# Forward stage: size of the first normalisation batch and the order of transpose jobs in the TensorE drain

A Trainium2 kernel in raw Bass, reviewed for correctness before it was run.

## The reference

~~~python
import numpy as np
import jax
import jax.numpy as jnp
def _softmax(x, axis=-1):
    return jax.nn.softmax(x, axis=axis)
def _gelu(x):
    return jax.nn.gelu(x, approximate=True)
def _silu(x):
    return jax.nn.silu(x)
def _sigmoid(x):
    return jax.nn.sigmoid(x)
def _layernorm(x, axis=-1, eps=1e-05):
    m = jnp.mean(x, axis=axis, keepdims=True)
    v = jnp.var(x, axis=axis, keepdims=True)
    return (x - m) / jnp.sqrt(v + eps)
def _scatter_add(tgt, idx, src, axis=0):
    return tgt.at[idx].add(src)
def _segment_sum(src, seg, n):
    return jax.ops.segment_sum(src, seg, n)
kernel_name = 'mk_conv_preact_d2_conv_nhwc64_r2_83c83b'
def setup_inputs(seed: int=0):
    np.random.seed(seed)
    _w = jnp.asarray
    def _rec_inputs():
        import jax
        import jax.numpy as jnp
        _gk = jax.random.key(seed)
        x = -0.0003929 + 0.9999 * jax.random.normal(jax.random.fold_in(_gk, 1), (32, 64, 32, 32), jnp.float32)
        return x
    x = _rec_inputs()
    def _L0_conv_setup():
        import jax, jax.numpy as jnp
        import numpy as np
        B, C, H, W = (32, 64, 32, 32)
        WS, SHIFT, HEADS = (8, 4, 4)
        HID = 4 * C
        META_H = 128
        TOK = WS * WS
        NW = H // WS * (W // WS)
        DH = C // HEADS
        def _rel_coords_log():
            idx = np.arange(WS)
            ch, cw = np.meshgrid(idx, idx, indexing='ij')
            coords = np.stack([ch, cw], 0).reshape(2, -1)
            rel = coords[:, :, None] - coords[:, None, :]
            rel = rel.transpose(1, 2, 0).reshape(-1, 2).astype(np.float32)
            return np.sign(rel) * np.log1p(np.abs(rel))
        def _attention_mask():
            m = np.zeros((H, W), np.float32)
            cnt = 0
            for hs in (slice(0, -WS), slice(-WS, -SHIFT), slice(-SHIFT, None)):
                for ws_ in (slice(0, -WS), slice(-WS, -SHIFT), slice(-SHIFT, None)):
                    m[hs, ws_] = cnt
                    cnt += 1
            mw = m.reshape(H // WS, WS, W // WS, WS).transpose(0, 2, 1, 3).reshape(-1, TOK)
            am = mw[:, None, :] - mw[:, :, None]
            return np.where(am != 0, -100.0, 0.0).astype(np.float32)
        _REL = jnp.asarray(_rel_coords_log())
        _MASK = jnp.asarray(_attention_mask())
        def _layer_norm(t, g, b, eps=1e-05):
            mu = t.mean(-1, keepdims=True)
            var = ((t - mu) ** 2).mean(-1, keepdims=True)
            return (t - mu) * jax.lax.rsqrt(var + eps) * g + b
        def _forward(x, qkv_w, qkv_b, proj_w, proj_b, meta_w1, meta_b1, meta_w2, meta_b2, tau, ln1_g, ln1_b, ln2_g, ln2_b, ffn_w1, ffn_b1, ffn_w2, ffn_b2):
            xs = jnp.roll(x, shift=(-SHIFT, -SHIFT), axis=(2, 3))
            xw = xs.transpose(0, 2, 3, 1).reshape(B, H // WS, WS, W // WS, WS, C)
            xw = xw.transpose(0, 1, 3, 2, 4, 5).reshape(B * NW, TOK, C)
            qkv = xw @ qkv_w + qkv_b
            q, k, v = jnp.split(qkv, 3, axis=-1)
            split = lambda t: t.reshape(B * NW, TOK, HEADS, DH).transpose(0, 2, 1, 3)
            q, k, v = (split(q), split(k), split(v))
            scores = jnp.einsum('bhqd,bhkd->bhqk', q, k)
            qn = jnp.linalg.norm(q, axis=-1, keepdims=True)
            kn = jnp.linalg.norm(k, axis=-1, keepdims=True)
            scores = scores / jnp.maximum(qn * kn.transpose(0, 1, 3, 2), 1e-06)
            scores = scores / jnp.clip(tau, 0.01)[None, :, None, None]
            bias = jax.nn.relu(_REL @ meta_w1 + meta_b1) @ meta_w2 + meta_b2
            bias = bias.T.reshape(HEADS, TOK, TOK)
            scores = scores + bias[None]
            scores = scores.reshape(B, NW, HEADS, TOK, TOK) + _MASK[None, :, None]
            attn = jax.nn.softmax(scores.reshape(B * NW, HEADS, TOK, TOK), axis=-1)
            out = jnp.einsum('bhqk,bhkd->bhqd', attn, v)
            out = out.transpose(0, 2, 1, 3).reshape(B * NW, TOK, C)
            out = out @ proj_w + proj_b
            om = out.reshape(B, H // WS, W // WS, WS, WS, C).transpose(0, 1, 3, 2, 4, 5).reshape(B, H, W, C)
            om = jnp.roll(om, shift=(SHIFT, SHIFT), axis=(1, 2))
            xin = x.transpose(0, 2, 3, 1)
            skip = xin + _layer_norm(om, ln1_g, ln1_b)
            ffn = jax.nn.gelu(skip @ ffn_w1 + ffn_b1, approximate=False) @ ffn_w2 + ffn_b2
            out = skip + _layer_norm(ffn, ln2_g, ln2_b)
            return out.transpose(0, 3, 1, 2)
        key = jax.random.key(seed)
        ks = jax.random.split(key, 8)
        s = lambda fan: 1.0 / np.sqrt(fan)
        return {'x': jax.random.normal(ks[0], (B, C, H, W), jnp.float32), 'qkv_w': jax.random.normal(ks[1], (C, 3 * C), jnp.float32) * s(C), 'qkv_b': jnp.zeros((3 * C,), jnp.float32), 'proj_w': jax.random.normal(ks[2], (C, C), jnp.float32) * s(C), 'proj_b': jnp.zeros((C,), jnp.float32), 'meta_w1': jax.random.normal(ks[3], (2, META_H), jnp.float32) * s(2), 'meta_b1': jnp.zeros((META_H,), jnp.float32), 'meta_w2': jax.random.normal(ks[4], (META_H, HEADS), jnp.float32) * s(META_H), 'meta_b2': jnp.zeros((HEADS,), jnp.float32), 'tau': jnp.ones((HEADS,), jnp.float32), 'ln1_g': jnp.ones((C,), jnp.float32), 'ln1_b': jnp.zeros((C,), jnp.float32), 'ln2_g': jnp.ones((C,), jnp.float32), 'ln2_b': jnp.zeros((C,), jnp.float32), 'ffn_w1': jax.random.normal(ks[5], (C, HID), jnp.float32) * s(C), 'ffn_b1': jnp.zeros((HID,), jnp.float32), 'ffn_w2': jax.random.normal(ks[6], (HID, C), jnp.float32) * s(HID), 'ffn_b2': jnp.zeros((C,), jnp.float32)}
    _L0_conv_all = _L0_conv_setup()
    _L0_conv_in = {k: v for k, v in _L0_conv_all.items() if k in ('qkv_w', 'qkv_b', 'proj_w', 'proj_b', 'meta_w1', 'meta_b1', 'meta_w2', 'meta_b2', 'tau', 'ln1_g', 'ln1_b', 'ln2_g', 'ln2_b', 'ffn_w1', 'ffn_b1', 'ffn_w2', 'ffn_b2')}
    del _L0_conv_all
    def _L1_conv_setup():
        import jax, jax.numpy as jnp
        import numpy as np
        N = 32
        CH = 64
        RES = 32
        LRF = 4
        LH = RES // LRF
        LW = RES // LRF
        L = LH * LW
        K = max(1, int(L * 0.1))
        NB = LRF * LRF
        OC = CH // 10 + 1
        INDIM = K * CH + L
        HID = INDIM
        OUTDIM = L * OC
        key = jax.random.key(seed)
        ks = jax.random.split(key, 8)
        x = jax.random.normal(ks[0], (N, CH, RES, RES), jnp.float32)
        conv_w = jax.random.normal(ks[1], (NB, CH), jnp.float32) * 0.05
        W1 = jax.random.normal(ks[2], (INDIM, HID), jnp.float32) * 0.02
        b1 = jnp.zeros((HID,), jnp.float32)
        W2 = jax.random.normal(ks[3], (HID, OUTDIM), jnp.float32) * 0.02
        b2 = jnp.zeros((OUTDIM,), jnp.float32)
        out_w = jax.random.normal(ks[4], (CH, OC), jnp.float32) * 0.05
        return dict(x=x, conv_w=conv_w, W1=W1, b1=b1, W2=W2, b2=b2, out_w=out_w, tau=1)
    _L1_conv_all = _L1_conv_setup()
    _L1_conv_in = {k: v for k, v in _L1_conv_all.items() if k in ('conv_w', 'W1', 'b1', 'W2', 'b2', 'out_w')}
    del _L1_conv_all
    return {'x': x, 'L0_conv_qkv_w': _L0_conv_in['qkv_w'], 'L0_conv_qkv_b': _L0_conv_in['qkv_b'], 'L0_conv_proj_w': _L0_conv_in['proj_w'], 'L0_conv_proj_b': _L0_conv_in['proj_b'], 'L0_conv_meta_w1': _L0_conv_in['meta_w1'], 'L0_conv_meta_b1': _L0_conv_in['meta_b1'], 'L0_conv_meta_w2': _L0_conv_in['meta_w2'], 'L0_conv_meta_b2': _L0_conv_in['meta_b2'], 'L0_conv_tau': _L0_conv_in['tau'], 'L0_conv_ln1_g': _L0_conv_in['ln1_g'], 'L0_conv_ln1_b': _L0_conv_in['ln1_b'], 'L0_conv_ln2_g': _L0_conv_in['ln2_g'], 'L0_conv_ln2_b': _L0_conv_in['ln2_b'], 'L0_conv_ffn_w1': _L0_conv_in['ffn_w1'], 'L0_conv_ffn_b1': _L0_conv_in['ffn_b1'], 'L0_conv_ffn_w2': _L0_conv_in['ffn_w2'], 'L0_conv_ffn_b2': _L0_conv_in['ffn_b2'], 'L1_conv_conv_w': _L1_conv_in['conv_w'], 'L1_conv_W1': _L1_conv_in['W1'], 'L1_conv_b1': _L1_conv_in['b1'], 'L1_conv_W2': _L1_conv_in['W2'], 'L1_conv_b2': _L1_conv_in['b2'], 'L1_conv_out_w': _L1_conv_in['out_w']}
def reference(x, L0_conv_qkv_w, L0_conv_qkv_b, L0_conv_proj_w, L0_conv_proj_b, L0_conv_meta_w1, L0_conv_meta_b1, L0_conv_meta_w2, L0_conv_meta_b2, L0_conv_tau, L0_conv_ln1_g, L0_conv_ln1_b, L0_conv_ln2_g, L0_conv_ln2_b, L0_conv_ffn_w1, L0_conv_ffn_b1, L0_conv_ffn_w2, L0_conv_ffn_b2, L1_conv_conv_w, L1_conv_W1, L1_conv_b1, L1_conv_W2, L1_conv_b2, L1_conv_out_w):
    import jax
    import jax.numpy as jnp
    def _L0_conv_ref(x, qkv_w, qkv_b, proj_w, proj_b, meta_w1, meta_b1, meta_w2, meta_b2, tau, ln1_g, ln1_b, ln2_g, ln2_b, ffn_w1, ffn_b1, ffn_w2, ffn_b2):
        import jax, jax.numpy as jnp
        import numpy as np
        B, C, H, W = (32, 64, 32, 32)
        WS, SHIFT, HEADS = (8, 4, 4)
        HID = 4 * C
        META_H = 128
        TOK = WS * WS
        NW = H // WS * (W // WS)
        DH = C // HEADS
        def _rel_coords_log():
            idx = np.arange(WS)
            ch, cw = np.meshgrid(idx, idx, indexing='ij')
            coords = np.stack([ch, cw], 0).reshape(2, -1)
            rel = coords[:, :, None] - coords[:, None, :]
            rel = rel.transpose(1, 2, 0).reshape(-1, 2).astype(np.float32)
            return np.sign(rel) * np.log1p(np.abs(rel))
        def _attention_mask():
            m = np.zeros((H, W), np.float32)
            cnt = 0
            for hs in (slice(0, -WS), slice(-WS, -SHIFT), slice(-SHIFT, None)):
                for ws_ in (slice(0, -WS), slice(-WS, -SHIFT), slice(-SHIFT, None)):
                    m[hs, ws_] = cnt
                    cnt += 1
            mw = m.reshape(H // WS, WS, W // WS, WS).transpose(0, 2, 1, 3).reshape(-1, TOK)
            am = mw[:, None, :] - mw[:, :, None]
            return np.where(am != 0, -100.0, 0.0).astype(np.float32)
        _REL = jnp.asarray(_rel_coords_log())
        _MASK = jnp.asarray(_attention_mask())
        def _layer_norm(t, g, b, eps=1e-05):
            mu = t.mean(-1, keepdims=True)
            var = ((t - mu) ** 2).mean(-1, keepdims=True)
            return (t - mu) * jax.lax.rsqrt(var + eps) * g + b
        def _forward(x, qkv_w, qkv_b, proj_w, proj_b, meta_w1, meta_b1, meta_w2, meta_b2, tau, ln1_g, ln1_b, ln2_g, ln2_b, ffn_w1, ffn_b1, ffn_w2, ffn_b2):
            xs = jnp.roll(x, shift=(-SHIFT, -SHIFT), axis=(2, 3))
            xw = xs.transpose(0, 2, 3, 1).reshape(B, H // WS, WS, W // WS, WS, C)
            xw = xw.transpose(0, 1, 3, 2, 4, 5).reshape(B * NW, TOK, C)
            qkv = xw @ qkv_w + qkv_b
            q, k, v = jnp.split(qkv, 3, axis=-1)
            split = lambda t: t.reshape(B * NW, TOK, HEADS, DH).transpose(0, 2, 1, 3)
            q, k, v = (split(q), split(k), split(v))
            scores = jnp.einsum('bhqd,bhkd->bhqk', q, k)
            qn = jnp.linalg.norm(q, axis=-1, keepdims=True)
            kn = jnp.linalg.norm(k, axis=-1, keepdims=True)
            scores = scores / jnp.maximum(qn * kn.transpose(0, 1, 3, 2), 1e-06)
            scores = scores / jnp.clip(tau, 0.01)[None, :, None, None]
            bias = jax.nn.relu(_REL @ meta_w1 + meta_b1) @ meta_w2 + meta_b2
            bias = bias.T.reshape(HEADS, TOK, TOK)
            scores = scores + bias[None]
            scores = scores.reshape(B, NW, HEADS, TOK, TOK) + _MASK[None, :, None]
            attn = jax.nn.softmax(scores.reshape(B * NW, HEADS, TOK, TOK), axis=-1)
            out = jnp.einsum('bhqk,bhkd->bhqd', attn, v)
            out = out.transpose(0, 2, 1, 3).reshape(B * NW, TOK, C)
            out = out @ proj_w + proj_b
            om = out.reshape(B, H // WS, W // WS, WS, WS, C).transpose(0, 1, 3, 2, 4, 5).reshape(B, H, W, C)
            om = jnp.roll(om, shift=(SHIFT, SHIFT), axis=(1, 2))
            xin = x.transpose(0, 2, 3, 1)
            skip = xin + _layer_norm(om, ln1_g, ln1_b)
            ffn = jax.nn.gelu(skip @ ffn_w1 + ffn_b1, approximate=False) @ ffn_w2 + ffn_b2
            out = skip + _layer_norm(ffn, ln2_g, ln2_b)
            return out.transpose(0, 3, 1, 2)
        return _forward(x, qkv_w, qkv_b, proj_w, proj_b, meta_w1, meta_b1, meta_w2, meta_b2, tau, ln1_g, ln1_b, ln2_g, ln2_b, ffn_w1, ffn_b1, ffn_w2, ffn_b2)
    def _L1_conv_ref(x, conv_w, W1, b1, W2, b2, out_w, tau):
        import jax, jax.numpy as jnp
        import numpy as np
        N = 32
        CH = 64
        RES = 32
        LRF = 4
        LH = RES // LRF
        LW = RES // LRF
        L = LH * LW
        K = max(1, int(L * 0.1))
        NB = LRF * LRF
        OC = CH // 10 + 1
        INDIM = K * CH + L
        HID = INDIM
        OUTDIM = L * OC
        n, c, H, W = x.shape
        xb = x.reshape(n, c, LRF, LH, LRF, LW).transpose(2, 4, 0, 1, 3, 5)
        xb = xb.reshape(NB, n, c, L)
        scores = jnp.einsum('gbcl,gc->gbl', xb, conv_w)
        e = jnp.exp(scores)
        p = e / jnp.sum(e, axis=-1, keepdims=True)
        _, idx = jax.lax.top_k(p, K)
        mask = jnp.sum(jax.nn.one_hot(idx, L, dtype=p.dtype), axis=2)
        st = jax.lax.stop_gradient(mask - p) + p
        out = st[:, :, None, :] * xb
        idx_s = jnp.sort(idx, axis=-1)
        gath = jnp.take_along_axis(out, idx_s[:, :, None, :], axis=-1)
        feat = jnp.concatenate([gath.transpose(0, 1, 3, 2).reshape(NB, n, K * c), st], axis=-1)
        h = jax.nn.relu(feat @ W1 + b1)
        rec = (h @ W2 + b2).reshape(NB, n, OC, LH, LW)
        grid = rec.reshape(LRF, LRF, n, OC, LH, LW).transpose(2, 3, 0, 4, 1, 5)
        grid = grid.reshape(n, OC, H, W)
        return jnp.einsum('bohw,co->bchw', grid, out_w)
    def _gn(v, G=32, eps=1e-05):
        B_, H_, W_, C_ = v.shape
        g = v.reshape(B_, H_, W_, G, C_ // G)
        m = jnp.mean(g, axis=(1, 2, 4), keepdims=True)
        s = jnp.var(g, axis=(1, 2, 4), keepdims=True)
        return ((g - m) / jnp.sqrt(s + eps)).reshape(v.shape)
    def _ln_c(v, eps=1e-06):
        m = jnp.mean(v, axis=-1, keepdims=True)
        s = jnp.var(v, axis=-1, keepdims=True)
        return (v - m) / jnp.sqrt(s + eps)
    def _ln_t(v, eps=1e-05):
        m = jnp.mean(v, axis=-1, keepdims=True)
        s = jnp.var(v, axis=-1, keepdims=True)
        return (v - m) / jnp.sqrt(s + eps)
    def _to_tokens(v):
        B_, H_, W_, C_ = v.shape
        return v.reshape(B_, H_ * W_, C_)
    def _from_tokens(t, like):
        return t.reshape(like.shape)
    x = x + _L0_conv_ref(_gn(x), L0_conv_qkv_w, L0_conv_qkv_b, L0_conv_proj_w, L0_conv_proj_b, L0_conv_meta_w1, L0_conv_meta_b1, L0_conv_meta_w2, L0_conv_meta_b2, L0_conv_tau, L0_conv_ln1_g, L0_conv_ln1_b, L0_conv_ln2_g, L0_conv_ln2_b, L0_conv_ffn_w1, L0_conv_ffn_b1, L0_conv_ffn_w2, L0_conv_ffn_b2)
    x = x + _L1_conv_ref(_gn(x), L1_conv_conv_w, L1_conv_W1, L1_conv_b1, L1_conv_W2, L1_conv_b2, L1_conv_out_w, 1)
    return x
_drawn_inputs = setup_inputs
def setup_inputs(seed=0):
    import zlib
    import numpy as np
    out = dict(_drawn_inputs(seed))
    spreads = {'L0_conv_qkv_b': (0.0, 0.1),
     'L0_conv_proj_b': (0.0, 0.1),
     'L0_conv_meta_b1': (0.0, 0.769),
     'L0_conv_meta_b2': (0.0, 0.8),
     'L0_conv_tau': (1.0, 0.2),
     'L0_conv_ln1_g': (1.0, 0.2),
     'L0_conv_ln1_b': (0.0, 0.1),
     'L0_conv_ln2_g': (1.0, 0.2),
     'L0_conv_ln2_b': (0.0, 0.1),
     'L0_conv_ffn_b1': (0.0, 0.1),
     'L0_conv_ffn_b2': (0.0, 0.1),
     'L1_conv_b1': (0.0, 0.8),
     'L1_conv_b2': (0.0, 0.8)}
    factors = {'L1_conv_conv_w': 8.0, 'L1_conv_W1': 8.0, 'L1_conv_W2': 8.0, 'L1_conv_out_w': 6.333}
    for name, (base, spread) in spreads.items():
        noise = np.random.default_rng([zlib.crc32(name.encode()), seed]).standard_normal(out[name].shape)
        drawn = base * np.exp(spread * noise) if base else spread * noise
        out[name] = jnp.asarray(drawn.astype(out[name].dtype))
    for name, factor in factors.items():
        out[name] = (out[name] * factor).astype(out[name].dtype)
    return out
~~~

## The kernel before

This version passed the check below.

Parts that the change does not touch are left out, as marked.

~~~python
from contextlib import ExitStack
import numpy as np
import concourse.bass as bass
from concourse import mybir
F32 = mybir.dt.float32
U32 = mybir.dt.uint32
ALU = mybir.AluOpType
ACT = mybir.ActivationFunctionType
X = mybir.AxisListType.X
B, C, H, W = 32, 64, 32, 32
PAIRS = B // 2
PIX = H * W
WS, SHIFT, HEADS = 8, 4, 4
DH = C // HEADS
TOK = WS * WS
UNITS = 2 * PAIRS
COLS = 512
WIN = 8
DUOS = 4 * UNITS
FFN = 4 * C
META = 128
SPAN = 2 * WS - 1
NORM_FLOOR = 1e-18
HALVES = ((0, 64), (64, 128))
ACT_HEADS, POOL_HEADS = range(0, 3), range(3, 4)
EXP_LN = "natural_log_exp_and_others"
BLOCKS = 16
TOP = 6
OC = C // 10 + 1
INDIM = TOP * C + TOK
MT = INDIM // 4
OUTDIM = TOK * OC
def after(eng, sem, count, limit=None):
    if isinstance(count, int):
        if limit is not None:
            count = min(count, limit)
        if count <= 0:
            return
    eng.wait_ge(sem, count)
def there(index, limit):
    return not isinstance(index, int) or 0 <= index < limit
def build(nc, x, qkv_w, proj_w, meta_w1, meta_b1, meta_w2, meta_b2, ffn_w1, ffn_b1, ffn_w2,
          conv_w, mlp_w1, mlp_b1, mlp_w2, mlp_b2, out_w, c_vecs, c_consts, c_rel, c_mask, c_iota,
          rec_dram, bias_dram, out):
    with ExitStack() as whole:
        def sb(stack, name, shape, dt=F32):
            return stack.enter_context(nc.sbuf_tensor(name, shape, dt))
        def ps(stack, name, shape):
            return stack.enter_context(nc.psum_tensor(name, shape, F32))
        def sem(stack, name):
            return stack.enter_context(nc.semaphore(name))
        LEAD = 512
# ... lines 53 to 65 left out
        RING = 8
# ... lines 67 to 180 left out
        with ExitStack() as stage:
# ... lines 182 to 267 left out
            WP_READY = 10
# ... lines 269 to 339 left out
        with ExitStack() as stage:
# ... lines 341 to 345 left out
            KEPT = 4
# ... lines 347 to 365 left out
            WINDOWS = [(i, m, w) for i in range(2) for m in range(2) for w in range(2)]
# ... lines 367 to 608 left out
            STEPS = range(PAIRS + 4)
# ... lines 610 to 719 left out
        SIDE = C + 2
        TURN = 2 * SIDE
# ... lines 722 to 725 left out
        with ExitStack() as stage:
            s = {k: sem(stage, "f_" + k) for k in (
                "w_in", "zero", "chain", "b2_mean", "hid_ps", "gelu", "out_ps", "out", "csq", "var_ps", "ln", "rstd",
                "rstd_ps", "scaled", "update", "placed", "sum_ps", "sums", "mean", "centred", "square", "sq_ps", "sqsum",
                "turn_var", "turn_rstd", "pixel_ps", "pixel_rstd", "turned", "turn_a", "turn_b")}
            FORWARD_LINKS = 6
            SETS = UNITS // 4
            turn = sb(stage, "turn", [128, 8, TURN])
            cw_in = sb(stage, "cw_in", [128, BLOCKS])
            sqsums = sb(stage, "sqsums", [128, PAIRS, W])
            to_pixels = sb(stage, "to_pixels", [W, 2, 128])
            turn_rstd = sb(stage, "turn_rstd", [W, PAIRS * 2])
            pixel_rstd = sb(stage, "pixel_rstd", [128, 2, PAIRS, 2])
            x_back = [sem(stage, f"x_back{k}") for k in range(2)]
            fsum = sb(stage, "fsum", [128, 2, 2])
            fb2 = sb(stage, "fb2", [128, 1])
            fb1s = sb(stage, "fb1s", [128, 2])
            b12 = sb(stage, "b12", [128, 1])
            sums = sb(stage, "f_sums", [128, 2, W])
            square = sb(stage, "square", [128, 2, PIX])
            hs = sb(stage, "hs", [128, 2, 4, COLS])
            cc = sb(stage, "fcc", [128, 8, COLS])
            csq = sb(stage, "fcsq", [128, 4, COLS])
            rv = sb(stage, "frv", [128, COLS])
            xr = sb(stage, "xr", [128, 2, PIX])
            h_all = ps(stage, "h_ps", [128, 4, COLS])
            h_ps = [h_all[:, m] for m in range(4)]
            c_ps = ps(stage, "c_ps", [128, COLS])
            n_ps = ps(stage, "f_n_ps", [128, COLS])
            r_all = ps(stage, "r_ps", [128, 2, COLS])
            r_ps = [r_all[:, m] for m in range(2)]
            mean_rows = mean_image[:, C - DH:C + DH]
            group_rows = mean_group[:, C - DH:C + DH]
            def rows(n):
                return slice(32 * n, 32 * (n + 1))
            def hidden(pe, i, k, half):
                u = 4 * i + k
                if there(u, UNITS):
                    after(pe, s["gelu"], 4 * (u - 1) + 2 * half + 2)
                    for a, (lo, hi) in enumerate(HALVES):
                        last = pe.matmul(h_ps[2 * half + a], fw1[lo:hi, a, half], xu[lo:hi, u], start=True, stop=True)
                    last.then_inc(s["hid_ps"], 1)
            def output(pe, i, k):
                u = 4 * i + k
                if there(u, UNITS):
                    if u == 0:
                        pe.wait_ge(s["chain"], FORWARD_LINKS)
                    pe.wait_ge(s["gelu"], 4 * u + 4)
                    after(pe, s["csq"], u)
                    for m in range(4):
                        lo, hi = HALVES[m % 2]
                        last = pe.matmul(c_ps[lo:hi, :], fw2[:, m // 2], hs[:, u % 2, m], start=(m < 2), stop=(m >= 2))
                    last.then_inc(s["out_ps"], 1)
            def variances(pe, b):
                if there(b, SETS):
                    pe.wait_ge(s["csq"], 4 * b + 4)
                    after(pe, s["sqsum"], 2 * (b - 2) + 1)
                    for k in range(4):
                        last = pe.matmul(n_ps[rows(k), :], mean_rows, csq[:, k], start=True, stop=True)
                    last.then_inc(s["var_ps"], 1)
            def spread_rstd(pe, b, half):
                if there(b, SETS):
                    pe.wait_ge(s["rstd"], b + 1)
                    after(pe, s["scaled"], 4 * b + 2 * half)
                    for k in range(2):
                        r = rows(2 * half + k)
                        last = pe.matmul(r_ps[k], spread_image[r], rv[r, :], start=True, stop=True)
                    last.then_inc(s["rstd_ps"], 1)
            def sum_rows(pe, src):
                for e in range(2):
                    for g in range(4):
                        at = 128 * (2 * g + e)
                        last = pe.matmul(n_ps[rows(g), 0:128], group_rows, src[:, at:at + 128], start=(e == 0), stop=(e == 1))
                return last
            def pair_sum(pe, b, k):
                p = 2 * b + k
                if there(p, PAIRS):
                    pe.wait_ge(s["placed"], 2 * p + 2)
                    if k == 0 and there(b + 1, SETS):
                        pe.wait_ge(s["ln"], b + 2)
                    elif k == 0:
                        pe.wait_ge(s["sqsum"], 2 * (b - 1) + 1)
                    elif b > 0:
                        pe.wait_ge(s["sqsum"], 2 * (b - 1) + 2)
                    else:
                        pe.wait_ge(s["centred"], 1)
                    sum_rows(pe, x1[:, p]).then_inc(s["sum_ps"], 1)
            def pair_mean(pe, b, k):
                p = 2 * b + k
                if there(p, PAIRS):
                    pe.wait_ge(s["sums"], p + 1)
                    pe.matmul(n_ps[:, 0:W], spread_image, sums[:, k], start=True, stop=True).then_inc(s["mean"], 1)
            def pair_square_sum(pe, b, k):
                p = 2 * b + k
                if there(p, PAIRS):
                    pe.wait_ge(s["square"], p + 1)
                    if k == 0:
                        pe.wait_ge(s["centred"], 2 * b + 2)
                    elif there(b + 1, SETS):
                        pe.wait_ge(s["centred"], 2 * (b + 1) + 1)
                    else:
                        pe.wait_ge(s["sqsum"], 2 * b + 1)
                    for e in range(2):
                        for g in range(4):
                            at = 128 * (2 * g + e)
                            last = pe.matmul(n_ps[rows(g), 128 * e:128 * (e + 1)], group_rows, square[:, k, at:at + 128],
                                             start=True, stop=True)
                    last.then_inc(s["sq_ps"], 1)
            def gelu(act, i, k):
                u = 4 * i + k
                if there(u, UNITS):
                    after(act, s["out_ps"], u - 1)
                    for m in range(4):
                        if m % 2 == 0:
                            act.wait_ge(s["hid_ps"], 2 * u + m // 2 + 1)
                        act.activation(hs[:, u % 2, m], h_ps[m], ACT.Gelu, bias=fb1s[:, m // 2:m // 2 + 1])\
                           .then_inc(s["gelu"], 1)
            def copy_output(act, i, k):
                u = 4 * i + k
                if there(u, UNITS):
                    act.wait_ge(s["out_ps"], u + 1)
                    after(act, s["placed"], u - 7)
                    act.activation(cc[:, u % 8], c_ps[:, :], ACT.Identity, bias=fb2[:, 0:1]).then_inc(s["out"], 1)
            def rstds(act, b):
                if there(b, SETS):
                    act.wait_ge(s["var_ps"], b + 1)
                    after(act, s["rstd_ps"], 2 * b)
                    act.preload_act_table_set(EXP_LN)
                    act.activation(rv[:, :], n_ps[:, :], ACT.Ln, bias=eps[:, 0:1]).then_inc(s["ln"], 1)
                    act.wait_ge(s["ln"], b + 1)
                    act.activation(rv[:, :], rv[:, :], ACT.Exp, scale=-0.5).then_inc(s["rstd"], 1)
            def square_output(dve, i, k):
                u = 4 * i + k
                if there(u, UNITS):
                    dve.wait_ge(s["out"], u + 1)
                    after(dve, s["var_ps"], u // 4)
                    dve.scalar_tensor_tensor(csq[:, k], c_ps[:, :], fb2[:, 0:1], cc[:, u % 8], ALU.add, ALU.mult)\
                       .then_inc(s["csq"], 1)
            def scale(dve, b, k):
                u = 4 * b + k
                if there(u, UNITS):
                    dve.wait_ge(s["rstd_ps"], u // 2 + 1)
                    dve.scalar_tensor_tensor(cc[:, u % 8], cc[:, u % 8], g2, r_ps[k % 2], ALU.mult, ALU.mult)\
                       .then_inc(s["scaled"], 1)
            def update(dve, b, k):
                u = 4 * b + k
                if there(u, UNITS):
                    dve.wait_ge(s["scaled"], u + 1)
                    dve.scalar_tensor_tensor(cc[:, u % 8], cc[:, u % 8], b12[:, 0:1], xu[:, u], ALU.add, ALU.add)\
                       .then_inc(s["update"], 1)
            def unroll_pieces(j):
                for r0, t0, t1 in ([(SHIFT, 0, 16)], [(16 + SHIFT, 0, 12), (0, 12, 16)])[j]:
                    yield r0, SHIFT, t0, t1, 0, W - SHIFT
                    yield r0, 0, t0, t1, W - SHIFT, W
            def place(dve, b, k):
                u = 4 * b + k
                if there(u, UNITS):
                    p, j = u // 2, u % 2
                    dve.wait_ge(s["update"], u + 1)
                    if j == 0:
                        dve.wait_ge(x_back[p % 2], 32 * (p // 2 + 1))
                    rolled = cc[:, u % 8].rearrange("c (h w) -> c h w", w=W)
                    for r0, c0, t0, t1, w0, w1 in unroll_pieces(j):
                        dst, src = (t.rearrange("c (h w) -> c h w", w=W)[:, r0:r0 + t1 - t0, c0:c0 + w1 - w0]
                                    for t in (x1[:, p], xr[:, p % 2]))
                        last = dve.tensor_tensor(dst, src, rolled[:, t0:t1, w0:w1], ALU.add)
                    last.then_inc(s["placed"], 1)
            def fold(dve, dst):
                return dve.tensor_reduce(dst, n_ps[:, 0:128].rearrange("c (h w) -> c w h", w=W), X, ALU.add)
            def fold_sum(dve, b, k):
                p = 2 * b + k
                if there(p, PAIRS):
                    dve.wait_ge(s["sum_ps"], p + 1)
                    fold(dve, sums[:, k]).then_inc(s["sums"], 1)
            def centre(dve, b, k):
                p = 2 * b + k
                if there(p, PAIRS):
                    dve.wait_ge(s["mean"], p + 1)
                    mean = n_ps[:, 0:W].rearrange("c (x w) -> c x w", x=4).unsqueeze(2).broadcast_to([128, 4, WS, WS])
                    for y in range(4):
                        last = dve.tensor_tensor(xs[:, p].rearrange("c (y x h w) -> c y x h w", y=4, x=4, h=WS)[:, y],
                                                 x1[:, p].rearrange("c (y h x w) -> c y x h w", y=4, h=WS, x=4)[:, y],
                                                 mean, ALU.subtract)
                    last.then_inc(s["centred"], 1)
            def fold_square(dve, b, k):
                p = 2 * b + k
                if there(p, PAIRS):
                    dve.wait_ge(s["sq_ps"], p + 1)
                    dve.tensor_reduce(sqsums[:, p].rearrange("c (x w) -> c x w", x=4),
                                      n_ps[:, 0:256].rearrange("c (x h w) -> c x w h", x=4, h=WS), X, ALU.add)\
                       .then_inc(s["sqsum"], 1)
            EARLY = 12
            BATCHES = ((0, EARLY), (EARLY, PAIRS))
            JOBS = 2 * PAIRS
            TURN_BANKS = [h_all[:, 0:2], h_all[:, 2:4], r_all[:, 0:2]]
            def turn_place(j):
                return j % 2 if j < 2 * EARLY else j % 3
            def turn_by_act(j):
                return j < 2 * EARLY or j % 2 == 1
            def taken(eng, j):
                if turn_by_act(j):
                    eng.wait_ge(s["turn_a"], sum(turn_by_act(i) for i in range(j + 1)))
                else:
                    eng.wait_ge(s["turn_b"], sum(not turn_by_act(i) for i in range(j + 1)))
            def turn_fill(j):
                return TURN_BANKS[turn_place(j)][:, :, 0:2 * TURN].rearrange("c y (e a n) -> c y e a n", e=2, a=2)
            def turn_blocks(j, e):
                return yt[:, j // 2].rearrange("c (h y e) a n -> c h y e a n", h=2, e=2)[:, j % 2, :, e]
            def turn_var(pe, b):
                first, last_pair = BATCHES[b]
                pe.wait_ge(s["sqsum"], last_pair)
                if b == 0:
                    pe.wait_ge(s["out"], UNITS)
                    pe.wait_ge(s["csq"], UNITS)
                else:
                    pe.wait_ge(s["pixel_rstd"], b)
                for p in range(first, last_pair):
                    last = pe.matmul(c_ps[0:W, 2 * p:2 * p + 2], sqsums[:, p], spread_image[:, 0:128:C], start=True, stop=True)
                last.then_inc(s["turn_var"], 1)
            def spread_pixels(pe, b):
                first, last_pair = BATCHES[b]
                pe.wait_ge(s["turn_rstd"], 2 * b + 2)
                for e in range(2):
                    last = pe.matmul(c_ps[:, 64 * (e + 1) + 2 * first:64 * (e + 1) + 2 * last_pair], to_pixels[:, e],
                                     turn_rstd[:, 2 * first:2 * last_pair], start=True, stop=True)
                last.then_inc(s["pixel_ps"], 1)
            def turn_job(pe, j):
                p, half = j // 2, j % 2
                pe.wait_ge(s["centred"], p + 1)
                if j == 0:
                    pe.wait_ge(s["zero"], 5)
                if j < 2:
                    pe.wait_ge(s["gelu"], 4 * UNITS)
                elif turn_place(j) == 2 and j < 2 * EARLY + 3:
                    pe.wait_ge(s["scaled"], UNITS)
                else:
                    taken(pe, max(i for i in range(j) if turn_place(i) == turn_place(j)))
                for n in range(4):
                    gp = 4 * half + n
                    last = pe.matmul(TURN_BANKS[turn_place(j)][:, n // 2, TURN * (n % 2):TURN * (n % 2 + 1)],
                                     xs[:, p, 128 * gp:128 * (gp + 1)], turn[:, gp], start=True, stop=True)
                last.then_inc(s["turned"], 1)
            def turn_rstds(act, b):
                first, last_pair = BATCHES[b]
                at = slice(2 * first, 2 * last_pair)
                act.wait_ge(s["turn_var"], b + 1)
                act.activation(turn_rstd[:, at], c_ps[0:W, at], ACT.Ln, bias=eps[0:W, 0:1]).then_inc(s["turn_rstd"], 1)
                act.wait_ge(s["turn_rstd"], 2 * b + 1)
                act.activation(turn_rstd[:, at], turn_rstd[:, at], ACT.Exp, scale=-0.5).then_inc(s["turn_rstd"], 1)
                act.wait_ge(s["pixel_ps"], b + 1)
                act.activation(pixel_rstd[:, :, first:last_pair].rearrange("c e p a -> c e (p a)"),
                               c_ps[:, 64:192].rearrange("c (e n) -> c e n", e=2)[:, :, at], ACT.Copy)\
                   .then_inc(s["pixel_rstd"], 1)
            def take_turned(act, j):
                act.wait_ge(s["pixel_rstd"], 1 if j < 2 * EARLY else 2)
                act.wait_ge(s["turned"], j + 1)
                for e in range(2):
                    for a in range(2):
                        last = act.activation(turn_blocks(j, e)[:, :, a], turn_fill(j)[:, :, e, a], ACT.Copy,
                                              scale=pixel_rstd[:, e, j // 2, a:a + 1])
                last.then_inc(s["turn_a"], 1)
            def multiply_turned(dve, j):
                dve.wait_ge(s["pixel_rstd"], 2)
                dve.wait_ge(s["turned"], j + 1)
                for e in range(2):
                    factor = pixel_rstd[:, e, j // 2].unsqueeze(1).unsqueeze(3).broadcast_to([128, 2, 2, SIDE])
                    last = dve.tensor_tensor(turn_blocks(j, e), turn_fill(j)[:, :, e], factor, ALU.mult)
                last.then_inc(s["turn_b"], 1)
            STEPS = range(SETS)
            def tensor_drain(pe):
                job = iter(range(JOBS))
                pair_mean(pe, 5, 1)
                output(pe, 7, 3)
                pair_square_sum(pe, 5, 0)
                spread_rstd(pe, 6, 1)
                turn_job(pe, next(job))
                variances(pe, 7)
                turn_job(pe, next(job))
                pair_sum(pe, 6, 0)
                spread_rstd(pe, 7, 0)
                pair_mean(pe, 6, 0)
                pair_square_sum(pe, 5, 1)
                pair_sum(pe, 6, 1)
                turn_var(pe, 0)
                pair_mean(pe, 6, 1)
                spread_pixels(pe, 0)
                pair_square_sum(pe, 6, 0)
                turn_job(pe, next(job))
                spread_rstd(pe, 7, 1)
                turn_job(pe, next(job))
                pair_sum(pe, 7, 0)
                turn_job(pe, next(job))
                turn_job(pe, next(job))
                pair_mean(pe, 7, 0)
                turn_job(pe, next(job))
                pair_square_sum(pe, 6, 1)
                turn_job(pe, next(job))
                turn_job(pe, next(job))
                pair_sum(pe, 7, 1)
                turn_job(pe, next(job))
                pair_mean(pe, 7, 1)
                turn_job(pe, next(job))
                pair_square_sum(pe, 7, 0)
                turn_job(pe, next(job))
                pair_square_sum(pe, 7, 1)
                turn_job(pe, next(job))
                turn_job(pe, next(job))
                turn_var(pe, 1)
                for j in job:
                    if j == 2 * EARLY:
                        spread_pixels(pe, 1)
                    turn_job(pe, j)
            def tensor_step(pe, n):
                hidden(pe, n, 0, 0)
                hidden(pe, n, 0, 1)
                pair_mean(pe, n - 3, 1)
                output(pe, n - 1, 3)
                hidden(pe, n, 1, 0)
                pair_square_sum(pe, n - 3, 0)
                hidden(pe, n, 1, 1)
                spread_rstd(pe, n - 2, 1)
                variances(pe, n - 1)
                output(pe, n, 0)
                hidden(pe, n, 2, 0)
                hidden(pe, n, 2, 1)
                pair_sum(pe, n - 2, 0)
                spread_rstd(pe, n - 1, 0)
                output(pe, n, 1)
                pair_mean(pe, n - 2, 0)
                hidden(pe, n, 3, 0)
                hidden(pe, n, 3, 1)
                pair_square_sum(pe, n - 3, 1)
                output(pe, n, 2)
                pair_sum(pe, n - 2, 1)
            def scalar_step(act, n):
                gelu(act, n, 0)
                copy_output(act, n - 1, 3)
                gelu(act, n, 1)
                rstds(act, n - 1)
                copy_output(act, n, 0)
                gelu(act, n, 2)
                copy_output(act, n, 1)
                gelu(act, n, 3)
                copy_output(act, n, 2)
            def vector_step(dve, n):
                square_output(dve, n, 0)
                fold_sum(dve, n - 2, 0)
                place(dve, n - 2, 2)
                scale(dve, n - 1, 0)
                centre(dve, n - 2, 0)
                square_output(dve, n, 1)
                place(dve, n - 2, 3)
                fold_square(dve, n - 3, 1)
                update(dve, n - 1, 0)
                scale(dve, n - 1, 1)
                fold_sum(dve, n - 2, 1)
                square_output(dve, n, 2)
                place(dve, n - 1, 0)
                centre(dve, n - 2, 1)
                update(dve, n - 1, 1)
                fold_square(dve, n - 2, 0)
                square_output(dve, n, 3)
                place(dve, n - 1, 1)
                scale(dve, n - 1, 2)
                scale(dve, n - 1, 3)
                update(dve, n - 1, 2)
                update(dve, n - 1, 3)
            with nc.Block() as block:
                @block.sync
                def _(sp):
                    for lo, hi in HALVES:
                        sp.dma_start(cw_in[lo:hi, :], conv_w).then_inc(s["w_in"], 16)
                    sp.dma_start(iota[:, :], c_iota).then_inc(iota_in, 16)
                    for p in range(PAIRS):
                        after(sp, s["placed"], 2 * p - 2)
                        for a, (lo, hi) in enumerate(HALVES):
                            sp.dma_start(xr[lo:hi, p % 2], x_pairs[a, :, p]).then_inc(x_back[p % 2], 16)
                @block.gpsimd
                def _(pool):
                    pool.memset(turn[:, :, :], 0.0).then_inc(s["zero"], 1)
                    pool.wait_ge(s["zero"], 1)
                    pool.wait_ge(s["w_in"], 32)
                    for a, (lo, hi) in enumerate(HALVES):
                        first = SIDE * a
                        last = pool.tensor_copy(turn[:, :, first:first + C],
                                                ident[:, lo:hi].unsqueeze(1).broadcast_to([128, 8, C]))
                    last.then_inc(s["zero"], 1)
                    for a, (lo, hi) in enumerate(HALVES):
                        first = SIDE * a + C
                        pool.wait_ge(s["zero"], 2 + a)
                        pool.tensor_copy(turn[lo:hi, :, first:first + 2],
                                         cw_in[lo:hi, :].rearrange("c (g b) -> c g b", b=2)).then_inc(s["zero"], 1)
                    pool.wait_ge(s["zero"], 4)
                    for e in range(2):
                        last = pool.tensor_copy(
                            to_pixels[:, e].rearrange("w (b h x) -> w b h x", b=2, h=WS),
                            ident[0:W, 16 * e:16 * (e + 1)].rearrange("w (b x) -> w b x", b=2).unsqueeze(2)
                            .broadcast_to([W, 2, WS, WS]))
                    last.then_inc(s["zero"], 1)
                    for p in range(PAIRS):
                        pool.wait_ge(s["centred"], p + 1)
                        after(pool, s["sq_ps"], p - 1)
                        pool.tensor_tensor(square[:, p % 2], xs[:, p], xs[:, p], ALU.mult).then_inc(s["square"], 1)
                @block.vector
                def _(dve):
                    links = [0]
                    def link(ins):
                        links[0] += 1
                        ins.then_inc(s["chain"], 1)
                        dve.wait_ge(s["chain"], links[0])
                    dve.wait_ge(forward_in, 16 * len(forward_loads))
                    link(dve.tensor_reduce(fsum[:, :, 0], fw2_in[:, :, :], X, ALU.add))
                    link(dve.tensor_scalar(fsum[:, :, 1], fsum[:, :, 0], -1.0 / C, None, ALU.mult))
                    link(dve.tensor_tensor(fw2[:, :, :], fw2_in[:, :, :],
                                           fsum[:, :, 1].unsqueeze(2).broadcast_to([128, 2, C]), ALU.add))
                    dve.wait_ge(s["b2_mean"], 1)
                    link(dve.tensor_tensor(fb2[:, :], ffn_bias, c_ps[:, 0:1], ALU.subtract))
                    link(dve.tensor_tensor(fb1s[:, :], fb1[:, :], c_ps[:, 1:3], ALU.add))
                    link(dve.tensor_tensor(b12[:, :], b1, b2, ALU.add))
                    assert links[0] == FORWARD_LINKS
                    for n in range(SETS + 3):
                        vector_step(dve, n)
                    for j in range(2 * EARLY, JOBS, 2):
                        multiply_turned(dve, j)
                @block.tensor
                def _(pe):
                    pe.wait_ge(forward_in, 16 * len(forward_loads))
                    pe.matmul(c_ps[:, 0:1], mean_image, ffn_bias, start=True, stop=True)
                    for m in range(2):
                        last = pe.matmul(c_ps[:, m + 1:m + 2], fw1[:, 0, m], b1, start=True, stop=True)
                    last.then_inc(s["b2_mean"], 1)
                    for n in STEPS:
                        tensor_step(pe, n)
                    tensor_drain(pe)
                @block.scalar
                def _(act):
                    act.wait_ge(forward_in, 16 * len(forward_loads))
                    act.wait_ge(s["chain"], FORWARD_LINKS)
                    for n in range(SETS + 1):
                        scalar_step(act, n)
                    turn_rstds(act, 0)
                    for j in range(2 * EARLY):
                        take_turned(act, j)
                    turn_rstds(act, 1)
                    for j in range(2 * EARLY + 1, JOBS, 2):
                        take_turned(act, j)
        scores = sb(whole, "scores_sb", [128, PAIRS, 8, 2])
        tail_in = sem(whole, "tail_in")
        tail_zero = sem(whole, "tail_zero")
        w1 = sb(whole, "w1", [128, TOP // 2, INDIM])
        w1s = sb(whole, "w1s", [128, INDIM])
        w2 = sb(whole, "w2", [MT, 4, OUTDIM])
        mb = sb(whole, "mb", [MT, 4])
        mb2r = sb(whole, "mb2r", [128, OUTDIM])
        ow = sb(whole, "ow", [128, 128])
        PICKS = 32
        r = sb(whole, "r", [128, 2, 64, PICKS])
        st_t = sb(whole, "st_t", [128, 2, 256])
        tail_loads = [(w1[:, :, :], mlp_w1[0:TOP * C].rearrange("(s k) n -> k s n", k=2 * C)),
                      (w2[:, :, :], mlp_w2.rearrange("(m k) n -> k m n", k=MT)), (mb[:, :], mlp_b1),
                      (mb2r[:, :], mlp_b2.rearrange("(a n) -> a n", a=1).broadcast_to([128, OUTDIM]))]
        for a, (lo, hi) in enumerate(HALVES):
            tail_loads += [(w1s[lo:hi, :], mlp_w1[TOP * C:INDIM])]
            tail_loads += [(ow[32 * q + OC * a:32 * q + OC * (a + 1), lo:hi], out_w) for q in range(4)]
        with ExitStack() as stage:
            s = {k: sem(stage, "t_" + k) for k in (
                "own", "rows", "exped", "pick", "picked_t", "picked_a", "picked_b", "st_t", "st_copied", "gathered",
                "gathered_copied", "feat_ps", "feat_a", "feat_b", "hid_ps", "hid", "rec_ps", "rec", "mixed",
                "added", "stored")}
            rec_out = [sem(stage, f"rec_out{h}") for h in range(2)]
            rec_in = [sem(stage, f"rec_in{h}") for h in range(2)]
            e = sb(stage, "e", [128, 4, TOK])
            pr, st, cm = (sb(stage, n, [128, 4, TOK]) for n in ("pr", "st", "cm"))
            esum = sb(stage, "esum", [128, 4])
            top = sb(stage, "top", [128, 4, 8])
            tidx = sb(stage, "tidx", [128, 4, 8], U32)
            tidf = sb(stage, "tidf", [128, 4, 8])
            zeros = sb(stage, "zeros", [128, TOK])
            sel = sb(stage, "sel", [128, TOP, 4, TOK])
            picked = [sb(stage, f"picked{k}", [128, 4, 128]) for k in range(2)]
            feat = sb(stage, "feat", [128, TOP // 2, 2, 256])
            hid = sb(stage, "mlp_hid", [MT, 4, COLS])
            rec = r[:, :, :, :].rearrange("c t n x -> c (t n x)")[:, 0:4 * OUTDIM].rearrange("c (t n) -> c t n", t=4)
            grid = xs[:, 0:4]
            psb = [ps(stage, f"bank{k}", [128, COLS]) for k in range(8)]
            ROW_TILES = (0, 2, 1, 3)
            def spread_picks(copy, n, t, half, b):
                lo, hi = HALVES[b]
                return copy(
                    r[lo:hi, t, :, 2 * (TOP * b + 3 * half):2 * (TOP * b + 3 * half + 3)]
                    .rearrange("c p (s a) -> c s p a", a=2),
                    psb[n % 2][lo:hi, 0:384].rearrange("c (s p a) -> c s p a", s=3, a=2))
            def spread_feat(copy, n, a):
                lo, hi = HALVES[a]
                src = psb[6 + n % 2][lo:hi, :].rearrange("c (m x) -> c m x", x=PICKS)[:, :, 0:4 * TOP]
                src = src.rearrange("c m (b s q a) -> c m b s q a", b=2, q=2, a=2)
                for q, (q_lo, q_hi) in enumerate(HALVES):
                    last = copy(feat[q_lo:q_hi, :, a, 32 * n:32 * (n + 1)].rearrange("c s (m b) -> c m b s", b=2),
                                src[:, :, :, :, q, a])
                return last
            def spread_rec(eng, h, a):
                eng.wait_ge(rec_out[h], 32)
# ... lines 1228 to 1429 left out
N_PICK = 13
def shape_constants():
# ... lines 1432 to 1453 left out
    iota = np.tile(np.arange(TOK, dtype=np.float32), (128, 1))
# ... lines 1455 to 1457 left out
_VECTORS = ["qkv_b", "proj_b", "ln1_g", "ln1_b", "ln2_g", "ln2_b", "ffn_b2", "tau"]
_L1 = ["conv_w", "W1", "b1", "W2", "b2", "out_w"]
_INS = ["x"] + [f"L0_conv_{n}" for n in _L0] + [f"L1_conv_{n}" for n in _L1]
def kernel(**inputs):
# ... lines 1462 to 1468 left out
    tau_rows = np.tile(np.repeat(vectors.pop("tau"), 4), 8)
    vectors = np.concatenate([a.reshape(-1, C) for a in vectors.values()]).T
    vectors = np.ascontiguousarray(np.concatenate([np.tile(vectors, (2, 1)), tau_rows[:, None]], axis=1))
# ... lines 1472 to 1475 left out
    for name, a in (given | {"c_vecs": vectors} | shape_constants()).items():
        arrays[f"in_{name}_dram"] = a
        args.append(nc.dram_tensor(f"in_{name}_dram", a.shape, mybir.dt.from_np(a.dtype), kind="ExternalInput").ap())
    args.append(nc.dram_tensor("rec_scratch", (512, OUTDIM), F32, kind="Internal").ap())
    args.append(nc.dram_tensor("bias_scratch", (HEADS, TOK * TOK), F32, kind="Internal").ap())
    args.append(nc.dram_tensor("out_0_dram", (B, C, H, W), F32, kind="ExternalOutput").ap())
# ... lines 1482 to 1485 left out
~~~

## The change

The pixel-transposing jobs at the end of the forward stage need per-pixel reciprocal deviations, which are computed in two batches of pairs. The change shrinks the first batch from 12 pairs to 10, so its variances can be computed right after the last channel variance and ScalarE can start emptying transposed banks sooner. The transpose jobs are spread through the remaining pair sums, means and square sums, so that TensorE works while VectorE folds and centres. The second batch's variance and spread matmuls are placed around job 21.

~~~diff
--- before.py
+++ after.py
@@ -913,9 +913,9 @@
                     dve.wait_ge(s["sq_ps"], p + 1)
                     dve.tensor_reduce(sqsums[:, p].rearrange("c (x w) -> c x w", x=4),
                                       n_ps[:, 0:256].rearrange("c (x h w) -> c x w h", x=4, h=WS), X, ALU.add)\
                        .then_inc(s["sqsum"], 1)
-            EARLY = 12
+            EARLY = 10
             BATCHES = ((0, EARLY), (EARLY, PAIRS))
             JOBS = 2 * PAIRS
             TURN_BANKS = [h_all[:, 0:2], h_all[:, 2:4], r_all[:, 0:2]]
             def turn_place(j):
@@ -993,49 +993,51 @@
                 last.then_inc(s["turn_b"], 1)
             STEPS = range(SETS)
             def tensor_drain(pe):
                 job = iter(range(JOBS))
+                def turn_jobs(count):
+                    for _ in range(count):
+                        turn_job(pe, next(job))
                 pair_mean(pe, 5, 1)
                 output(pe, 7, 3)
                 pair_square_sum(pe, 5, 0)
                 spread_rstd(pe, 6, 1)
-                turn_job(pe, next(job))
+                turn_jobs(1)
                 variances(pe, 7)
-                turn_job(pe, next(job))
+                turn_var(pe, 0)
+                turn_jobs(1)
                 pair_sum(pe, 6, 0)
                 spread_rstd(pe, 7, 0)
+                spread_pixels(pe, 0)
                 pair_mean(pe, 6, 0)
+                turn_jobs(1)
                 pair_square_sum(pe, 5, 1)
+                turn_jobs(2)
                 pair_sum(pe, 6, 1)
-                turn_var(pe, 0)
+                turn_jobs(1)
                 pair_mean(pe, 6, 1)
-                spread_pixels(pe, 0)
+                turn_jobs(1)
                 pair_square_sum(pe, 6, 0)
-                turn_job(pe, next(job))
                 spread_rstd(pe, 7, 1)
-                turn_job(pe, next(job))
+                turn_jobs(1)
                 pair_sum(pe, 7, 0)
-                turn_job(pe, next(job))
-                turn_job(pe, next(job))
+                turn_jobs(2)
                 pair_mean(pe, 7, 0)
-                turn_job(pe, next(job))
+                turn_jobs(1)
                 pair_square_sum(pe, 6, 1)
-                turn_job(pe, next(job))
-                turn_job(pe, next(job))
+                turn_jobs(2)
                 pair_sum(pe, 7, 1)
-                turn_job(pe, next(job))
+                turn_jobs(1)
                 pair_mean(pe, 7, 1)
-                turn_job(pe, next(job))
+                turn_jobs(1)
                 pair_square_sum(pe, 7, 0)
-                turn_job(pe, next(job))
+                turn_jobs(1)
                 pair_square_sum(pe, 7, 1)
-                turn_job(pe, next(job))
-                turn_job(pe, next(job))
+                turn_jobs(2 * EARLY + 1 - 16)
                 turn_var(pe, 1)
-                for j in job:
-                    if j == 2 * EARLY:
-                        spread_pixels(pe, 1)
-                    turn_job(pe, j)
+                turn_jobs(1)
+                spread_pixels(pe, 1)
+                turn_jobs(JOBS - 2 * EARLY - 2)
             def tensor_step(pe, n):
                 hidden(pe, n, 0, 0)
                 hidden(pe, n, 0, 1)
                 pair_mean(pe, n - 3, 1)
~~~

## The check

The check is the build for the chip, then a run in the instruction-level simulator with its race detector on. The run must end, and the outputs must be finite and agree with the reference within bounds. The ways it can end:

A. it passes
B. a data race: two accesses to the same memory (SBUF, PSUM or DRAM) that nothing orders, a PSUM bank conflict among them
C. a semaphore race: a wait that different increments can meet, or an increment or clear that is not ordered with a wait and can change what the wait sees
D. deadlock or hang: instructions wait on each other for ever, whether the build finds the cycle, the simulator stops, or the run times out
E. NaN or inf turns up in an output or on the way
F. wrong values: finite, but they differ from the reference by more than the check allows
G. a read of memory that was never written or still holds another tile's data, or an access out of bounds
H. the build refuses the kernel: no space, an operand or instruction that the hardware rules do not allow, or a check of the builder such as low-precision accumulation
I. the chip stops the program with an error

## The review, before the run

**Job count.** The `turn_jobs` calls issue 1, 1, 1, 2, 1, 1, 1, 2, 1, 2, 1, 1, 1 jobs, which are jobs 0 to 15. Then `2 * EARLY + 1 - 16` = 5 gives 16 to 20, one gives 21, and `JOBS - 2 * EARLY - 2` = 10 gives 22 to 31. The total is 32, so the iterator is neither exhausted early nor left with jobs.

**Deadlock around the earlier `turn_var(pe, 0)`.** It waits for `sqsum` >= 10.
- The square sums of pairs 8 and 9 are issued in `tensor_step` 7. VectorE folds pair 9 in `vector_step` 7, before `square_output(dve, n, 3)`.
- The `out` and `csq` waits for 32 need `output(pe, 7, 3)`, which is earlier in the drain. `variances(pe, 7)` has already waited for `csq` >= 32 and `sqsum` >= 11, so `turn_var` adds no new dependency on VectorE.

**`spread_pixels(pe, 0)`** waits for `turn_rstd` >= 2. ScalarE reaches it after `rstds(7)`, which needs `var_ps` 8 and `rstd_ps` 14. Both are issued earlier on TensorE. Job 2 is the first job that needs a take (`turn_a` >= 1), and it comes after `spread_pixels(pe, 0)`. Every later early job j needs only take j-2.

**VectorE order.** Sums, means, square sums and rstd spreads keep their relative order. The waits of steps 8 to 10 still match: `sum_ps` 13, `rstd_ps` 15, `mean` 13, `sq_ps` 12, and so on.

**Bank rotation at the new boundary.** `turn_place` switches to `j % 3` at 20.
- Job 20 gets place 2 (`r_all`). 20 < 23, so it waits for `scaled` >= 32, and `spread_rstd(pe, 7, 1)` is already issued.
- Job 21 gets place 0, last used by job 18, so it waits for `turn_a` >= 19.
- Job 22 gets place 1, last used by job 19, so it waits for `turn_a` >= 20.
- Job 23 gets place 2. It fails the `< 23` test and waits on job 20 through `turn_b` >= 1.
- Job 24 waits on job 21 through `turn_a` >= 21.

None of jobs 0 to 21 needs batch 1's factors, so `turn_var(pe, 1)` and `spread_pixels(pe, 1)` cannot block themselves. ScalarE finishes takes 0 to 19 and then meets `turn_rstds(act, 1)`.

**`c_ps`.** The last output is read under `out` and `csq`. Ln reads columns 0:20 before the spread, through `turn_rstd`. Copy reads 64:84 and 128:148, exactly what was written. `turn_var(pe, 1)` waits for `pixel_rstd` >= 1 and writes 20:32. The second spread writes 84:96 and 148:160. No unwritten column is read, and TensorE and ScalarE never hold the bank together. The Trainium skill's "PSUM — Partial Sum Buffer" page makes such an overlap an error even on disjoint columns.

**`n_ps`.** Its guards (`ln`, `sums`, `centred`, `sqsum`) and the order of its users are unchanged.

**Least trusted place: the memory under `yt`.** Its declaration is not shown. `xu`, `xs`, `x1` and `yt` are 64 to 66 KiB per partition each, too much together. `LEAD = 512` equals 16 × (1056 − 1024), which suggests that `yt` overlays `xs` with a 512-column lead.
- Under that layout job j writes `xs` columns [528j − 512, 528j + 16), and job j+1 reads from 512(j+1). For j <= 31 the write never reaches a later job's input, and `turned` >= j+1 covers the earlier ones.
- The other reader is Pool's square. Early jobs touch columns below 10048, inside pairs 0 to 9. `sqsum` >= 10 implies `square` >= 10, and ScalarE is ordered after it through `turn_var`.
- Centring of pairs 10 to 15 lies above column 10240, so starting takes earlier is still ordered. Batch 1 waits for all 16.

**Other checks.**
- `turn` and `to_pixels` are ready: job 0 waits for `zero` >= 5 before any spread.
- `pixel_rstd` waits: ScalarE jobs below 20 need 1 and the rest need 2. VectorE starts at job 20 and waits for 2.
- Each semaphore touched has one incrementing engine, in program order.
- Ln and Exp still follow the `EXP_LN` preload in `rstds(7)`.
- The arithmetic per pair is unchanged.

A 92%, B 3%, C 1%, D 2%, E 0.5%, F 0.5%, G 0.5%, H 0.3%, I 0.2%.

Forecast: A.

## The result

The version passed the check. It also gave the right result on a Trainium2 chip.

## An earlier try

An earlier version of this change deadlocked:

~~~text
DeadlockException: Deadlock detected!
simulate(): machine quiescent with 9 timeline(s) still parked — deadlock:
  core 0 I-10447: parked on SemWait { wait: SyncWait { sync_type: semaphore, id: 200, ant_name: Some("f_turned"), wait_mode: sem_ge_imm, wait_value: Some(32), wait_reg: None }, receive_overhead_ns: 8 }
  core 0 I-10448: parked on DeviceAcquire { device: Engine { engine: Activation, component: WAIT_STAGE }, role: OTHER, parts: DeviceParts { mask: 65535, mode: 0 } }
  core 0 I-10449: parked on DeviceAcquire { device: Engine { engine: Activation, component: WAIT_STAGE }, role: OTHER, parts: DeviceParts { mask: 65535, mode: 0 } }
  core 0 I-10450: parked on DeviceAcquire { device: Engine { engine: Activation, component: WAIT_STAGE }, role: OTHER, parts: DeviceParts { mask: 65535, mode: 0 } }
  core 0 I-10455: parked on DeviceAcquire { device: Engine { engine: Activation, component: WAIT_STAGE }, role: OTHER, parts: DeviceParts { mask: 65535, mode: 0 } }
  core 0 I-10459: parked on SemWait { wait: SyncWait { sync_type: semaphore, id: 97, ant_name: Some("barrier_Pool_Activation_PE_DVE_SP_release"), wait_mode: sem_ge_imm, wait_value: Some(1), wait_reg: None }, receive_overhead_ns: 12 }
[cut]
~~~

From that version to this one:

~~~diff
--- before.py
+++ after.py
@@ -1026,19 +1026,19 @@
                 pair_square_sum(pe, 6, 1)
                 turn_jobs(2)
                 pair_sum(pe, 7, 1)
                 turn_jobs(1)
                 pair_mean(pe, 7, 1)
                 turn_jobs(1)
                 pair_square_sum(pe, 7, 0)
                 turn_jobs(1)
                 pair_square_sum(pe, 7, 1)
-                turn_jobs(2 * EARLY + 1 - 17)
+                turn_jobs(2 * EARLY + 1 - 16)
                 turn_var(pe, 1)
                 turn_jobs(1)
                 spread_pixels(pe, 1)
                 turn_jobs(JOBS - 2 * EARLY - 2)
             def tensor_step(pe, n):
                 hidden(pe, n, 0, 0)
                 hidden(pe, n, 0, 1)
                 pair_mean(pe, n - 3, 1)
                 output(pe, n - 1, 3)
~~~

## Which parts matter

Each of these was run through the same check:

- the change without its part at lines 917 to 917 (from `EARLY = 12`) of the kernel before: deadlocked ("DeadlockException: Deadlock detected! / simulate(): machine quiescent with 9 timeline(s) still parked — deadlock: /   core 0 I-10282: parked on SemWait { wait: SyncWait { sync_type: semaphore, id: 196, ant_name: Some("f_turn_var"), wait_mode: sem_ge_imm, wait_value: Some(1), wait_reg: None }, receive_overhead_ns: 8 }")
- the change without its part at lines 1001 to 1037 (from `turn_job(pe, next(job))`) of the kernel before: passed the check

## Why

**The first batch fits its new place only because it is smaller.** In `tensor_drain` the call `turn_var(pe, 0)` now follows `variances(pe, 7)`. It waits `pe.wait_ge(s["sqsum"], last_pair)`, which is 10 with `EARLY = 10`. At that point TensorE has issued square sums up to `pair_square_sum(pe, 5, 0)`, pair 10, so `sqsum` can reach 11. `variances(pe, 7)` has itself already waited for 11 (`2 * (b - 2) + 1`) and for `csq` >= 32. VectorE's `square_output` follows ScalarE's `out`, so `out` >= 32 holds too. The moved call therefore waits for nothing that is not already reached.

The run with the new order but `EARLY = 12` decides this. `turn_var(pe, 0)` then needs `sqsum` >= 12. Pair 11's square sum, `pair_square_sum(pe, 5, 1)`, comes later on the same TensorE queue, so TensorE waits for an instruction behind its own wait. ScalarE, at `act.wait_ge(s["turn_var"], b + 1)` in `turn_rstds(act, 0)`, is parked on `f_turn_var` >= 1, as the tool shows. TensorE's own park is not in the printed lines; it follows from the code. The reverse run, `EARLY = 10` with the old order, passed: the reorder needs the smaller batch, but the smaller batch does not need the reorder.

**The job counts add up to 32.** Before the last large group the drain issues 16 jobs. Then come 2 × 10 + 1 − 16 = 5, then 1, then 32 − 20 − 2 = 10. The old tail `for j in job:` issued whatever was left; the new tail states a count.

The earlier try wrote `- 17`, which gives 4 and a total of 31. TensorE's drain ends after job 30. ScalarE's last trip, j = 31 of `range(2 * EARLY + 1, JOBS, 2)`, waits `act.wait_ge(s["turned"], j + 1)`, which is 32. The tool shows that wait on `f_turned`. No instruction holds it back: the 32nd increment was never issued. An overcount would instead exhaust `next(job)` while the kernel is built (not run).

**The spreads stand before the first job that needs them.** Besides their inputs (`centred`, and `zero` for job 0), jobs 0 and 1 wait only for `gelu`. Job 2 reuses bank pair 0 and waits for `turn_a` >= 1, which needs `pixel_rstd` >= 1. `spread_pixels(pe, 0)` comes before it. In the second batch, jobs 20, 21 and 22 wait for `scaled` >= 32, `turn_a` >= 19 and `turn_a` >= 20: the first is met by VectorE's `scale`, the other two by first-batch takes, and none needs the second batch's factors. Job 23 waits for `turn_b` >= 1, and VectorE's take of job 20 needs `pixel_rstd` >= 2. `spread_pixels(pe, 1)` stands after job 21, ahead of job 23. Placing either spread behind that first dependent job would close a cycle (not run).

**`c_ps` columns follow the batch.** The variance matmuls write 0:20 and then 20:32. The spreads write 64:84 and 128:148, then 84:96 and 148:160. The Ln and the Copy in `turn_rstds` read the same slices through `at`. `turn_var(pe, 1)` waits for `pixel_rstd` >= 1 before it touches the bank again.

**Not settled.** The declaration of `yt` is left out, so the overlay on `xs` is inferred from `LEAD = 512`. The pass with the race detector on fits that reading but does not prove it. No run shown varies `EARLY` beyond 10 and 12; 11 would just meet the count above (not run).

## On a chip

The version also gave the right result on a Trainium2 chip, so for that run little stays open. A simulator pass alone would leave the chip's own timing and arithmetic open: the Trainium skill's "PSUM — Partial Sum Buffer" page says the hardware does not arbitrate when two engines meet in one bank and quadrant, but reports an error, and colliding reads mostly return wrong data. Nothing shown says how many chip runs were made.

## The review in hindsight

The forecast was right, and two steps decided it. The first was the job count, "The total is 32, so the iterator is neither exhausted early nor left with jobs". The earlier try failed at exactly that sum, with 31.

The second was that `variances(pe, 7)` "has already waited for `csq` >= 32 and `sqsum` >= 11, so `turn_var` adds no new dependency on VectorE". The run with `EARLY = 12` shows how narrow that margin is: 11 is reachable there and 12 is not. The review used the number but did not say that the smaller batch is what makes the earlier place possible.

The bank rotation from job 20 to job 24 was worked out with the right semaphore values. It gave job 23 as the one that waits for VectorE's take of job 20, but left it to the reader that `spread_pixels(pe, 1)` must therefore come before job 23.

The review marked the `yt` overlay as inferred from `LEAD` and gave it the least trust, which was fair with the declaration left out. No real flaw in its reasoning shows.

## What to carry to other kernels

When a loop that drains an iterator is replaced by stated counts, add them up against the consumers' last wait: one job too few left ScalarE waiting for a 32nd increment that was never issued. When a wait moves earlier on an in-order queue, list which increments depend on work issued before it on that same queue. Here 11 were available, so a wait for 10 passed and a wait for 12 deadlocked. A batch size and the place of its first use should be checked as one change.
